# xDeepFM forward pass: linear term, two-layer CIN, deep network, 2048 rows

A Trainium2 kernel in raw Bass, and a series of changes to it. Each change is traced through the code, then its result is given.

The batch of 2048 rows is worked through as 16 tiles of 128 rows, each in four steps of eight embedding dimensions. Pool gathers the embeddings of 26 fields, the tensor engine turns them and spreads pairs of features over partitions in three PSUM slots `bc`, and seven of the thirteen pairs are spread instead by DMA from `x0_rows` into `xb`. The scalar engine squares, copies and applies the sigmoid, the vector engine multiplies each pair by `xk`, the tensor engine accumulates in `xn` and `y2`, and Pool adds the results into `sum1` and `sum2`. After the last contraction the deep network runs in four groups of 512 columns, with operands split into high and low parts, in buffers that reuse the bytes of the `cin` allocations. Counting semaphores with per-step thresholds order all engines and DMAs.

## The inputs

The reference program's inputs, by name, type and shape:

~~~text
r_dense: float32 [2048, 13]
r_sparse: int32 [2048, 26]
L0_rec_tables: float32 [26, 1250, 32]
L0_rec_lin_sparse_w: float32 [26, 1250]
L0_rec_lin_dense_w: float32 [13]
L0_rec_conv1_w: float32 [128, 676]
L0_rec_conv1_b: float32 [128]
L0_rec_conv2_w: float32 [128, 1664]
L0_rec_conv2_b: float32 [128]
L0_rec_cin_w: float32 [128, 1]
L0_rec_cin_b: float32 [1]
L0_rec_W1: float32 [845, 1024]
L0_rec_b1: float32 [1024]
L0_rec_W2: float32 [1024, 512]
L0_rec_b2: float32 [512]
L0_rec_W3: float32 [512, 256]
L0_rec_b3: float32 [256]
L0_rec_deep_w: float32 [256, 1]
L0_rec_deep_b: float32 [1]
L0_rec_bias: float32 [1]
~~~

## The kernel

This version passes the check below.

~~~python
from contextlib import ExitStack
import numpy as np
import concourse.bass as bass
from concourse import mybir
F32 = mybir.dt.float32
F32R = mybir.dt.float32r
I32 = mybir.dt.int32
ALU = mybir.AluOpType
ACT = mybir.ActivationFunctionType
AX_X = mybir.AxisListType.X
P = 128
B, M, V, D, ND = 2048, 26, 1250, 32, 13
ROW = D + 1
TILES = B // P
STEP_D = 8
STEPS = D // STEP_D
Q = STEP_D // 2
COLS = STEP_D * P
CHUNK = 512
H = 64
PAIRS = M // 2
K1 = 3
NU = PAIRS + K1
F1N, F2N, F3N = 1024, 512, 256
KD = 7
DEEP_ROWS = M * ROW + ND
LAST_E = M * ROW - (KD - 1) * P
LAST_K = LAST_E + ND
GROUPS = B // CHUNK
ACCS = [(0, m) for m in range(F1N // P)] + [(1, m) for m in range(F2N // P)] + [(2, m) for m in range(F3N // P)]
LAYER_ROWS = (KD, F1N // P, F2N // P)
HIDDEN = (F1N + F2N) // P
assert len(ACCS) % 2 == 0
PER_GROUP = 14
PART = 16
ORDER = [3, 10, 4, 0, 7, 11, 5, 1, 8, 2, 9, 12, 6]
BY_PE = (3, 4, 7, 8, 9, 10)
assert sorted(ORDER) == list(range(PAIRS))
BY_DMA = tuple(n for n in range(PAIRS) if n not in BY_PE)
STEP_WORK = (
    ("fill", (("K", 0), ("K", 1), ("K", 2))),
    ("of_last", (9, 10, 11, 12)),
    ("fill", (("T", 0), ("D", 0), ("D", 1))),
    ("first", 0),
    ("fill", (3, 4)),
    ("of_this", (0, 1, 2)),
    ("first", 1),
    ("fill", (7, 8)),
    ("of_this", (3, 4)),
    ("fill", (9, 10)),
    ("of_this", (5, 6, 7, 8)),
)
LEFT = STEP_WORK[1][1]
SL_DEEP = 2
DEEP_PARTS = range(0, 4), range(4, KD)
SLOTS = 3
PRO_FILLS = 6
DUMPS = 2
def step_fills(sl, ahead):
    fills = [use for kind, what in STEP_WORK if kind == "fill" for use in what]
    if ahead == 0 and sl == STEPS - 1:
        fills = [use for use in fills if not is_k(use)]
    if ahead == 0 and sl >= STEPS - 2:
        fills = [use for use in fills if not is_t(use)]
    if ahead == 0 or sl != SL_DEEP:
        fills = [use for use in fills if not is_d(use)]
    return fills
def is_k(use):
    return isinstance(use, tuple) and use[0] == "K"
def is_t(use):
    return isinstance(use, tuple) and use[0] == "T"
def is_d(use):
    return isinstance(use, tuple) and use[0] == "D"
def is_product(use):
    return isinstance(use, int)
def group_of(n):
    return int(2 * ORDER[n] >= PER_GROUP)
assert all(group_of(BY_PE[i]) != group_of(BY_PE[i + 1]) for i in range(0, len(BY_PE), 2))
def fill_at(sl, use, ahead):
    return sum(len(step_fills(i, ahead)) for i in range(sl)) + step_fills(sl, ahead).index(use)
def before(place, ahead):
    past = [(-1, use) for use in step_fills(STEPS - 1, 1)]
    here = [(sl, use) for sl in range(STEPS) for use in step_fills(sl, ahead)]
    return (past + here)[len(past) + place - SLOTS]
TILE_FILLS = sum(len(step_fills(sl, 1)) for sl in range(STEPS))
assert TILE_FILLS % SLOTS == 0 and PRO_FILLS % SLOTS == 0
AHEAD = 6, 14, 20
assert AHEAD[-1] <= M
def feature_pairs():
    rows = [(k, p) for k in range(K1) for p in range(P)]
    pairs = {(0, h): (h, h) for h in range(M)}
    free = [r for r in rows if r not in pairs]
    for h in range(M):
        for m in range(h + 1, M):
            pairs[free.pop(0)] = (h, m)
    return pairs
def build(nc, table, sparse, dense_t, lin_dense, pair_a, pair_b, diag_a, diag_b, w2rows, conv1_b, conv2_b,
          cin_w, scalars, W1, b1, W2, b2, W3, b3, deep_w, select, ident_f, out):
    with ExitStack() as ctx:
        def sb(name, shape, dt=F32):
            return ctx.enter_context(nc.sbuf_tensor(name, shape, dt))
        def pb(name, shape, dt=F32):
            return ctx.enter_context(nc.psum_tensor(name, shape, dt))
        def sem(name):
            return ctx.enter_context(nc.semaphore(name))
        deep_t = sb("deep_t", [P, KD, B])
        sum1 = sb("sum1", [P, B])
        sum2 = sb("sum2", [P, B])
        lin_sum = sb("lin_sum", [P, TILES])
        idf = sb("idf", [P, P])
        w_raw = [sb("w_raw0", [P, F1N // P, P])]
        bd1 = sb("bd1", [P, F1N // P])
        bd2 = sb("bd2", [P, F2N // P])
        bd3 = sb("bd3", [P, F3N // P])
        wdo = sb("wdo", [P, F3N // P])
        cw1 = sb("cw1", [P, 1])
        cwd = sb("cwd", [LAST_K, 1])
        cw2 = sb("cw2", [P, 1])
        sc3 = sb("sc3", [P, 3])
        bias_out = sb("bias_out", [P, 1])
        orow = sb("orow", [P, CHUNK])
        bias1 = sb("bias1", [P, 1])
        bias2 = sb("bias2", [P, 1])
        IDX_N = TILES * M
        def at_start(n, first_col, pattern, **sizes):
            return sum2[:, first_col:first_col + n].rearrange(pattern, **sizes)
        raw_idx = at_start(IDX_N, 0, "p (t m) -> p t m", m=M).bitcast(I32)
        field_base = at_start(IDX_N, IDX_N, "p (t m) -> p t m", m=M).bitcast(I32)
        wrapped = at_start(IDX_N, 2 * IDX_N, "p (t m) -> p t m", m=M)
        w1a = at_start(K1 * P, 3 * IDX_N, "p (k o) -> p k o", k=K1)
        w1b = at_start(K1 * P, 3 * IDX_N + K1 * P, "p (k o) -> p k o", k=K1)
        da = deep_t[0:M, 0:2, :].rearrange("p k b -> p (k b)")[:, 0:M * P]
        db = deep_t[0:M, 2:4, :].rearrange("p k b -> p (k b)")[:, 0:M * P]
        diag = deep_t[0:M, 4, 0:P]
        cin = ExitStack()
        def sc(name, shape, dt=F32):
            return cin.enter_context(nc.sbuf_tensor(name, shape, dt))
        idx_all = sc("idx_all", [P, TILES, M], I32)
        idx_stage = sc("idx_stage", [P, M], I32)
        emb = sc("emb", [P, 2 * PER_GROUP, ROW])
        halves = sc("halves", [P, D, 2, 2, PART], F32R)
        idr = sc("idr", [P, P], F32R)
        sel = sc("sel", [P, NU, P], F32R)
        w1s = sc("w1s", [P, K1, P])
        w2s = sc("w2s", [P, PAIRS, H])
        sq = [sc(f"sq{k}", [P, COLS]) for k in range(K1)]
        hp = [sc(f"hp{i}", [P, COLS]) for i in range(len(BY_PE))]
        xb = [sc(f"xb{i}", [P, COLS]) for i in range(len(BY_DMA))]
        x0t = [sc(f"x0t{i}", [P, CHUNK], F32R) for i in range(STEPS)]
        xk = [sc(f"xk{i}", [P, COLS]) for i in range(2)]
        r1 = sc("r1", [P, STEPS, CHUNK])
        r2 = sc("r2", [P, STEPS, CHUNK])
        cin.close()
        x_hi = sb("x_hi", [P, KD, CHUNK], F32R)
        x_lo = sb("x_lo", [P, KD, CHUNK], F32R)
        w_raw.append(sb("w_raw1", [P, F1N // P, P]))
        w_hi = [sb(f"w_hi{i}", [P, F1N // P, P], F32R) for i in range(2)]
        w_lo = [sb(f"w_lo{i}", [P, F1N // P, P], F32R) for i in range(2)]
        h_raw = [sb(f"h_raw{i}", [P, CHUNK]) for i in range(2)]
        h_hi = sb("h_hi", [P, HIDDEN, CHUNK], F32R)
        h_lo = sb("h_lo", [P, HIDDEN, CHUNK], F32R)
        h3 = sb("h3", [P, F3N // P, B])
        bc = [pb(f"bc{i}", [P, COLS]) for i in range(SLOTS)]
        xn = pb("xn", [P, CHUNK])
        y2 = pb("y2", [P, CHUNK])
        x0_rows = nc.dram_tensor("x0_rows", (TILES, M * ROW, P), F32, kind="Internal").ap()
        idx_loaded = sem("idx_loaded")
        sel_loaded = sem("sel_loaded")
        w1_loaded = sem("w1_loaded")
        w2_loaded = sem("w2_loaded")
        deep_loaded = sem("deep_loaded")
        end_loaded = sem("end_loaded")
        w_loaded = [sem(f"w_loaded{i}") for i in range(2)]
        iota_done = sem("iota_done")
        idx_step = sem("idx_step")
        w1_step = sem("w1_step")
        pads_cleared = sem("pads_cleared")
        sel_rounded = sem("sel_rounded")
        bias_summed = sem("bias_summed")
        idx_staged = sem("idx_staged")
        pool_held = sem("pool_held")
        sp_held = sem("sp_held")
        gathered = sem("gathered")
        high_made = sem("high_made")
        low_made = sem("low_made")
        lin_done = sem("lin_done")
        x0t_copied = sem("x0t_copied")
        deep_copied = sem("deep_copied")
        dumped = sem("dumped")
        spread = [sem(f"spread{i}") for i in range(len(BY_DMA))]
        filled = sem("filled")
        squared = sem("squared")
        multiplied = sem("multiplied")
        contracted = sem("contracted")
        k_contracted = sem("k_contracted")
        xk_made = sem("xk_made")
        xn_read = sem("xn_read")
        y2_read = sem("y2_read")
        r1_step = sem("r1_step")
        r2_step = sem("r2_step")
        acc_ready = sem("acc_ready")
        w_high = sem("w_high")
        w_low = sem("w_low")
        x_high = sem("x_high")
        x_low = sem("x_low")
        h_high = sem("h_high")
        h_low = sem("h_low")
        act_done = sem("act_done")
        out_ready = sem("out_ready")
        row_ready = sem("row_ready")
        stored = sem("stored")
        ALL_STEPS = TILES * STEPS
        def filled_by(t, sl, use, ahead):
            return t * TILE_FILLS + (PRO_FILLS + fill_at(sl, use, ahead) + 1)
        def slot_of(sl, use, ahead):
            return fill_at(sl, use, ahead) % SLOTS
        def squared_by(s, k):
            return s * K1 + (K1 + k + 1)
        def multiplied_by(s, n):
            return s * PAIRS + (n + 1)
        def contracted_by(s, n):
            return s * PAIRS + (n + 1)
        def k_contracted_by(s, c):
            return s * 2 + (2 + c + 1)
        def product(n):
            return hp[BY_PE.index(n)] if n in BY_PE else xb[BY_DMA.index(n)]
        GATHERED = 16 * M
        FOLDS = 2
        SUMS = STEPS - 1 + FOLDS
        def part_view(i, c):
            return halves[:, c:D:2, :, i, 0:PER_GROUP].rearrange("p (s q) g m -> p s q g m", q=Q)
        def numbers(c):
            return emb[:, :, 0:D].rearrange("p (g m) (s c q) -> p c s q g m", m=PER_GROUP, c=2, q=Q)[:, c, :, :, :, :]
        def over_tiles(eng, tile):
            tile(0, True, 2)
            with eng.Fori(1, TILES - 2) as t:
                tile(t, False, 2)
            tile(TILES - 2, False, 1)
            tile(TILES - 1, False, 0)
        N_ACC = len(ACCS)
        def over_groups(eng, group):
            group(0, True, False)
            with eng.Fori(1, GROUPS - 1) as g:
                group(g, False, False)
            group(GROUPS - 1, False, True)
        X_AFTER = {F1N // P + i: range(2 * i, min(2 * i + 2, KD)) for i in range(-(-KD // 2))}
        def x_tile(k):
            return slice(0, LAST_K if k == KD - 1 else P)
        def weights_by(g, a):
            return g * (16 * N_ACC // 2) + 16 * (a // 2 + 1)
        block = ctx.enter_context(nc.Block())
        SEL_LOADED, W1_LOADED, W2_LOADED, DEEP_LOADED, END_LOADED = 48, 80, 48, 64, 112
        @block.sync
        def _(sp):
            sp.dma_start(raw_idx, sparse.rearrange("(t p) m -> p t m", p=P)).then_inc(idx_loaded, 16)
            sp.dma_start(idf[:, :], ident_f).then_inc(sel_loaded, 16)
            for i in range(2):
                half = slice(i * NU // 2, (i + 1) * NU // 2)
                sp.dma_start(hp[i][:, :].rearrange("p (u o) -> p u o", o=P), select[:, half, :]).then_inc(sel_loaded, 16)
            for dst, src in ((bias1[:, :], conv1_b.rearrange("(p o) -> p o", o=1)), (w1a, pair_a), (w1b, pair_b),
                             (da, diag_a), (db, diag_b)):
                sp.dma_start(dst, src).then_inc(w1_loaded, 16)
            sp.dma_start(w2s[:, :, :], w2rows).then_inc(w2_loaded, 16)
            for c in range(2):
                sp.dma_start(bias2[H * c:H * c + H, :], conv2_b[H:2 * H].rearrange("(p o) -> p o", o=1)).then_inc(w2_loaded, 16)
            for dst, src in ((deep_t[LAST_E:LAST_K, KD - 1, :], dense_t),
                             (bd1[:, :], b1), (bd2[:, :], b2), (bd3[:, :], b3)):
                sp.dma_start(dst, src).then_inc(deep_loaded, 16)
            for dst, src in ((wdo[:, :], deep_w),
                             (cw1[0:H, :], cin_w[0:H, :]), (cw1[H:P, :], cin_w[0:H, :]),
                             (cw2[0:H, :], cin_w[H:2 * H, :]),
                             (cw2[H:P, :], cin_w[H:2 * H, :]),
                             (cwd[:, :], lin_dense.rearrange("(p o) -> p o", o=1)),
                             (sc3[:, :], scalars)):
                sp.dma_start(dst, src).then_inc(end_loaded, 16)
            def load_weights(a):
                layer, m = ACCS[a]
                sp.dma_start(w_raw[a % 2][:, 0:LAYER_ROWS[layer], :], (W1, W2, W3)[layer][m]).then_inc(w_loaded[a % 2], 16)
            load_weights(0)
            def hold():
                sp.sem_inc(sp_held, 1)
            def dump(t):
                sp.wait_ge(deep_copied, t * 2 + 2)
                hold()
                cols = bass.ds(t * P, P)
                sp.dma_start(x0_rows[bass.ds(t, 1), 0:(KD - 1) * P, :].rearrange("t (k p) b -> p (t k) b", p=P),
                             deep_t[:, 0:KD - 1, cols]).then_inc(dumped, 16)
                sp.dma_start(x0_rows[bass.ds(t, 1), (KD - 1) * P:M * ROW, :].rearrange("t p b -> p (t b)"),
                             deep_t[0:LAST_E, KD - 1, cols]).then_inc(dumped, 16)
            def await_dump(t):
                sp.wait_ge(dumped, t * (16 * DUMPS) + 16 * DUMPS)
                hold()
            def spread_by_dma(t, sl, i):
                for f in range(2):
                    first = (2 * ORDER[BY_DMA[i]] + f) * ROW + sl * STEP_D
                    row = x0_rows[bass.ds(t, 1), first:first + STEP_D, :].rearrange("t d b -> t (d b)")
                    sp.dma_start(xb[i][H * f:H * f + H, :], row.to_broadcast([H, COLS])).then_inc(spread[i], 16)
            def tile(t, is_first, ahead):
                for sl in range(STEPS):
                    s = t * STEPS + sl
                    if sl == SL_DEEP + 1 and ahead > 0:
                        dump(t + 1)
                    for i, n in enumerate(BY_DMA):
                        if not (is_first and sl == 0):
                            sp.wait_ge(contracted, contracted_by(s - 1, n))
                            hold()
                        spread_by_dma(t, sl, i)
                if ahead > 0:
                    await_dump(t + 1)
            dump(0)
            await_dump(0)
            over_tiles(sp, tile)
            sp.wait_ge(contracted, ALL_STEPS * PAIRS)
            load_weights(1)
            def deep_group(g, is_first, is_last):
                for a in range(N_ACC):
                    if not (is_last and a + 2 >= N_ACC):
                        sp.wait_ge(w_low, g * N_ACC + (a + 1))
                        hold()
                        load_weights((a + 2) % N_ACC)
            over_groups(sp, deep_group)
            sp.wait_ge(row_ready, GROUPS)
            sp.dma_start(out.rearrange("(g n) -> g n", n=CHUNK),
                         orow[0:32 * (GROUPS - 1) + 1:32, :]).then_inc(stored, 16)
            sp.wait_ge(stored, 16)
        @block.gpsimd
        def _(pool):
            nc.gpsimd.iota(field_base, [[0, TILES], [V, M]], base=0, channel_multiplier=0).then_inc(iota_done, 1)
            nc.gpsimd.memset(halves[:, :, :, :, :].bitcast(F32), 0.0).then_inc(pads_cleared, 1)
            nc.gpsimd.memset(emb[:, M:2 * PER_GROUP, :], 0.0).then_inc(pads_cleared, 1)
            def hold():
                pool.sem_inc(pool_held, 1)
            def stage(t):
                hold()
                nc.gpsimd.tensor_copy(idx_stage[:, :], idx_all[:, bass.ds(t, 1), :].rearrange("p a m -> p (a m)")).then_inc(idx_staged, 1)
                pool.wait_ge(idx_staged, t + 1)
                hold()
            def gather(fields):
                for m in fields:
                    nc.gpsimd.indirect_dma_start(
                        out=emb[:, m, :], out_offset=None, in_=table,
                        in_offset=bass.IndirectOffsetOnAxis(ap=idx_stage[:, m:m + 1], axis=0)).then_inc(gathered, 16)
            def make_low(t):
                pool.wait_ge(high_made, t * 2 + 2)
                for c in range(2):
                    nc.gpsimd.tensor_tensor(part_view(1, c), numbers(c), part_view(0, c), ALU.subtract).then_inc(low_made, 1)
            def add_up(t, sl, r, step, read, each, out_sum):
                s = t * STEPS + sl
                pool.wait_ge(read, s * each + each)
                if sl > 1:
                    pool.wait_ge(step, t * SUMS + (sl - 1))
                nc.gpsimd.tensor_tensor(r[:, 0, :], r[:, 0, :], r[:, sl, :], ALU.add).then_inc(step, 1)
                if sl == STEPS - 1:
                    pool.wait_ge(step, t * SUMS + (STEPS - 1))
                    nc.gpsimd.tensor_tensor(r[:, 0, 0:2 * P], r[:, 0, 0:2 * P], r[:, 0, 2 * P:4 * P], ALU.add).then_inc(step, 1)
                    pool.wait_ge(step, t * SUMS + STEPS)
                    nc.gpsimd.tensor_tensor(out_sum[:, bass.ds(t * P, P)], r[:, 0, 0:P], r[:, 0, P:2 * P], ALU.add).then_inc(step, 1)
            pool.wait_ge(idx_step, 4)
            stage(0)
            gather(range(M))
            make_low(0)
            def free_emb(t, dense_turned):
                pool.wait_ge(filled, dense_turned)
                pool.wait_ge(lin_done, t + 1)
                pool.wait_ge(low_made, t * 2 + 2)
                stage(t + 1)
            free_emb(0, 3)
            gather(range(AHEAD[2]))
            def tile(t, is_first, ahead):
                if not is_first:
                    add_up(t - 1, STEPS - 1, r2, r2_step, y2_read, 1, sum2)
                if ahead > 0:
                    gather(range(AHEAD[2], M))
                add_up(t, 1, r1, r1_step, xn_read, 2, sum1)
                if ahead > 0:
                    make_low(t + 1)
                add_up(t, 2, r1, r1_step, xn_read, 2, sum1)
                add_up(t, 1, r2, r2_step, y2_read, 1, sum2)
                if ahead > 1:
                    free_emb(t + 1, filled_by(t, SL_DEEP, ("D", 1), ahead))
                    gather(range(AHEAD[0]))
                add_up(t, 3, r1, r1_step, xn_read, 2, sum1)
                if ahead > 1:
                    gather(range(AHEAD[0], AHEAD[1]))
                add_up(t, 2, r2, r2_step, y2_read, 1, sum2)
                if ahead > 1:
                    gather(range(AHEAD[1], AHEAD[2]))
            over_tiles(pool, tile)
            add_up(TILES - 1, STEPS - 1, r2, r2_step, y2_read, 1, sum2)
        @block.vector
        def _(dve):
            dve.wait_ge(idx_loaded, 16)
            nc.vector.tensor_scalar(wrapped, raw_idx, 0.0, float(V), ALU.is_lt, ALU.mult).then_inc(idx_step, 1)
            dve.wait_ge(idx_step, 1)
            nc.vector.tensor_tensor(wrapped, wrapped, raw_idx, ALU.add).then_inc(idx_step, 1)
            dve.wait_ge(idx_step, 2)
            nc.vector.tensor_scalar(wrapped, wrapped, 0.0, float(V - 1), ALU.max, ALU.min).then_inc(idx_step, 1)
            dve.wait_ge(idx_step, 3)
            dve.wait_ge(iota_done, 1)
            nc.vector.tensor_tensor(idx_all[:, :, :], wrapped, field_base, ALU.add).then_inc(idx_step, 1)
            dve.wait_ge(w1_loaded, W1_LOADED)
            nc.vector.tensor_tensor(da, da, db, ALU.add).then_inc(w1_step, 1)
            dve.wait_ge(w1_step, 1)
            nc.vector.tensor_reduce(diag, da.rearrange("p (m o) -> p o m", o=P), AX_X, ALU.add).then_inc(w1_step, 1)
            nc.vector.tensor_tensor(w1s[:, :, :], w1a, w1b, ALU.add).then_inc(w1_step, 1)
            dve.wait_ge(w1_step, 3)
            nc.vector.tensor_scalar(w1s[:, :, :], w1s[:, :, :], 0.5, None, ALU.mult).then_inc(w1_step, 1)
            dve.wait_ge(w1_step, 4)
            nc.vector.tensor_scalar(diag, diag, -0.5, None, ALU.mult).then_inc(w1_step, 1)
            dve.wait_ge(w1_step, 5)
            nc.vector.tensor_scalar(w1s[0:M, 0, :], w1s[0:M, 0, :], 4.0, None, ALU.mult).then_inc(w1_step, 1)
            dve.wait_ge(w1_step, 6)
            nc.vector.tensor_tensor(w1s[0:M, 0, :], w1s[0:M, 0, :], diag, ALU.add).then_inc(w1_step, 1)
            dve.wait_ge(end_loaded, END_LOADED)
            nc.vector.tensor_reduce(bias_out[:, :], sc3[:, :], AX_X, ALU.add).then_inc(bias_summed, 1)
            def sum_linear(t):
                dve.wait_ge(gathered, t * GATHERED + GATHERED)
                nc.vector.tensor_reduce(lin_sum[:, bass.ds(t, 1)], emb[:, 0:M, D], AX_X, ALU.add).then_inc(lin_done, 1)
            sum_linear(0)
            def tile(t, is_first, ahead):
                for sl in range(STEPS):
                    s = t * STEPS + sl
                    start = is_first and sl == 0
                    for n in range(PAIRS):
                        if n == 0:
                            dve.wait_ge(xk_made, s * 2 + 2)
                        if n in BY_PE:
                            dve.wait_ge(filled, filled_by(t, sl, n, ahead))
                            if not start:
                                dve.wait_ge(contracted, contracted_by(s - 1, n))
                            x = bc[slot_of(sl, n, ahead)]
                        else:
                            i = BY_DMA.index(n)
                            dve.wait_ge(spread[i], s * 32 + 32)
                            x = xb[i]
                        nc.vector.tensor_tensor(product(n)[:, :], x[:, :], xk[sl % 2][:, :], ALU.mult).then_inc(multiplied, 1)
                        if n == 8 and sl == 1 and ahead > 0:
                            sum_linear(t + 1)
            over_tiles(dve, tile)
            def lower_x(g, k):
                dve.wait_ge(x_high, g * KD + (k + 1))
                rows = x_tile(k)
                nc.vector.tensor_tensor(x_lo[rows, k, :], deep_t[rows, k, bass.ds(g * CHUNK, CHUNK)], x_hi[rows, k, :],
                                        ALU.subtract).then_inc(x_low, 1)
            def lower_w(g, a):
                dve.wait_ge(w_high, g * N_ACC + (a + 1))
                ks = slice(0, LAYER_ROWS[ACCS[a % N_ACC][0]])
                nc.vector.tensor_tensor(w_lo[a % 2][:, ks, :], w_raw[a % 2][:, ks, :], w_hi[a % 2][:, ks, :],
                                        ALU.subtract).then_inc(w_low, 1)
            for k in range(KD):
                lower_x(0, k)
            lower_w(0, 0)
            dve.wait_ge(r1_step, TILES * SUMS)
            dve.wait_ge(r2_step, TILES * SUMS)
            def deep_group(g, is_first, is_last):
                for a in range(N_ACC):
                    if not (is_last and a == N_ACC - 1):
                        lower_w(g, a + 1)
                    if a < HIDDEN:
                        dve.wait_ge(h_high, g * HIDDEN + (a + 1))
                        nc.vector.tensor_tensor(h_lo[:, a, :], h_raw[a % 2][:, :], h_hi[:, a, :], ALU.subtract).then_inc(h_low, 1)
                    if a in X_AFTER and not is_last:
                        for k in X_AFTER[a]:
                            lower_x(g + 1, k)
            over_groups(dve, deep_group)
        @block.tensor
        def _(pe):
            def turn_x0(slot, sl):
                for q in range(Q):
                    d = sl * STEP_D + 2 * q
                    last = nc.tensor.matmul(bc[slot][:, q * P:(q + 1) * P],
                                            halves[:, d:d + 2, :, :, :].rearrange("p c g i m -> p (c g i m)"),
                                            idr[:, :], start=True, stop=True)
                last.then_inc(filled, 1)
            def turn_deep(slot, ks):
                rows = emb[:, 0:M, :].rearrange("p m e -> p (m e)")
                for at, k in enumerate(ks):
                    n = min(P, M * ROW - k * P)
                    last = nc.tensor.transpose(bc[slot][0:n, at * P:(at + 1) * P], rows[:, k * P:k * P + n], idf[:, :])
                last.then_inc(filled, 1)
            def spread_pair(n, slot, x):
                for c in range(2):
                    first = H * c + (H // 2) * group_of(n)
                    rows = slice(first, first + H // 2)
                    last = nc.tensor.matmul(bc[slot][:, c * CHUNK:(c + 1) * CHUNK], sel[rows, ORDER[n], :], x[rows, :],
                                            start=True, stop=True)
                last.then_inc(filled, 1)
            def spread_sum(k, slot, x):
                for c in range(2):
                    rows = slice(H * c, H * c + H)
                    last = nc.tensor.matmul(bc[slot][:, c * CHUNK:(c + 1) * CHUNK], sel[rows, PAIRS + k, :], x[rows, :],
                                            start=True, stop=True)
                last.then_inc(filled, 1)
            def contract_k(c):
                cols = slice(c * CHUNK, (c + 1) * CHUNK)
                for k in range(K1):
                    last = nc.tensor.matmul(xn[:, :], w1s[:, k, :], sq[k][:, cols], start=(k == 0), stop=(k == K1 - 1))
                last.then_inc(k_contracted, 1)
            def contract(n):
                src = product(n)
                for c in range(2):
                    last = nc.tensor.matmul(y2[H * c:H * c + H, :], w2s[:, ORDER[n], :], src[:, c * CHUNK:(c + 1) * CHUNK],
                                            start=(n == 0), stop=(n == PAIRS - 1))
                last.then_inc(contracted, 1)
            def slot_free(t, sl, use, is_first, ahead):
                place = fill_at(sl, use, ahead)
                if is_first and place < SLOTS:
                    pe.wait_ge(squared, place + 1)
                    return
                at, held = before(place, ahead)
                s = t * STEPS + at
                if is_product(held):
                    pe.wait_ge(multiplied, multiplied_by(s, held))
                elif is_k(held):
                    pe.wait_ge(squared, squared_by(s, held[1]))
                elif is_t(held):
                    pe.wait_ge(x0t_copied, s + 3)
                else:
                    pe.wait_ge(deep_copied, t * 2 + (3 + held[1]))
            def fill(t, sl, use, ahead):
                slot = slot_of(sl, use, ahead)
                s = t * STEPS + sl
                if is_product(use):
                    spread_pair(use, slot, x0t[sl])
                elif is_k(use):
                    if use[1] == 0:
                        pe.wait_ge(x0t_copied, s + 2)
                    spread_sum(use[1], slot, x0t[(sl + 1) % STEPS])
                elif is_t(use):
                    if sl == 2:
                        pe.wait_ge(low_made, t * 2 + 4)
                    turn_x0(slot, (sl + 2) % STEPS)
                else:
                    turn_deep(slot, DEEP_PARTS[use[1]])
            pe.wait_ge(sel_rounded, 3)
            pe.wait_ge(low_made, 2)
            turn_x0(0, 0)
            turn_x0(1, 1)
            turn_deep(2, range(KD))
            for k in range(K1):
                pe.wait_ge(x0t_copied, min(k + 1, 2))
                if k == 2:
                    pe.wait_ge(deep_copied, 2)
                spread_sum(k, k, x0t[0])
            pe.wait_ge(w1_step, 7)
            pe.wait_ge(squared, K1)
            contract_k(0)
            pe.wait_ge(xn_read, 1)
            contract_k(1)
            pe.wait_ge(w2_loaded, W2_LOADED)
            pe.wait_ge(deep_loaded, DEEP_LOADED)
            def tile(t, is_first, ahead):
                for sl in range(STEPS):
                    s = t * STEPS + sl
                    start = is_first and sl == 0
                    final = ahead == 0 and sl == STEPS - 1
                    there = step_fills(sl, ahead)
                    for kind, what in STEP_WORK:
                        if kind == "fill":
                            uses = [use for use in what if use in there]
                            for use in uses:
                                if is_product(use):
                                    slot_free(t, sl, use, is_first, ahead)
                            for use in uses:
                                if not is_product(use):
                                    slot_free(t, sl, use, is_first, ahead)
                                fill(t, sl, use, ahead)
                        elif kind == "of_last" and not start:
                            for n in what:
                                pe.wait_ge(multiplied, multiplied_by(s - 1, n))
                                contract(n)
                        elif kind == "of_this":
                            if what[0] == 0 and not start:
                                pe.wait_ge(y2_read, s)
                            for n in what:
                                pe.wait_ge(multiplied, multiplied_by(s, n))
                                contract(n)
                        elif kind == "first" and not final:
                            if what == 0:
                                pe.wait_ge(squared, squared_by(s, K1 - 1))
                            pe.wait_ge(xn_read, s * 2 + (2 + what))
                            contract_k(what)
                    if final:
                        for n in LEFT:
                            pe.wait_ge(multiplied, multiplied_by(s, n))
                            contract(n)
            over_tiles(pe, tile)
            def deep_group(g, is_first, is_last):
                for a, (layer, m) in enumerate(ACCS):
                    pe.wait_ge(w_high, g * N_ACC + (a + 1))
                    pe.wait_ge(w_low, g * N_ACC + (a + 1))
                    if not (is_first and a < 2):
                        pe.wait_ge(act_done, g * N_ACC + (a - 1))
                    rows = LAYER_ROWS[layer]
                    for k in range(rows):
                        part = x_tile(k) if layer == 0 else slice(0, P)
                        if layer == 0:
                            hi, lo, at = x_hi, x_lo, k
                            if m == 0:
                                pe.wait_ge(x_high, g * KD + (k + 1))
                                pe.wait_ge(x_low, g * KD + (k + 1))
                        else:
                            hi, lo, at = h_hi, h_lo, (layer - 1) * (F1N // P) + k
                            if m == 0:
                                pe.wait_ge(h_high, g * HIDDEN + (at + 1))
                                pe.wait_ge(h_low, g * HIDDEN + (at + 1))
                        for i, (w, x) in enumerate(((w_hi, hi), (w_lo, hi), (w_hi, lo))):
                            last = nc.tensor.matmul(bc[a % 2][:, 0:CHUNK], w[a % 2][part, k, :], x[part, at, :],
                                                    start=(k == 0 and i == 0), stop=(k == rows - 1 and i == 2))
                    last.then_inc(acc_ready, 1)
            over_groups(pe, deep_group)
            pe.wait_ge(end_loaded, END_LOADED)
            pe.wait_ge(xn_read, ALL_STEPS * 2)
            pe.wait_ge(r1_step, TILES * SUMS)
            pe.wait_ge(r2_step, TILES * SUMS)
            pe.wait_ge(lin_done, TILES)
            terms = [(cw1[:, :], sum1[:, :]), (cw2[:, :], sum2[:, :]), (cwd[:, :], deep_t[0:LAST_K, KD - 1, :])]
            terms += [(wdo[:, k:k + 1], h3[:, k, :]) for k in range(F3N // P)]
            for n, (w, x) in enumerate(terms):
                if n == 3:
                    pe.wait_ge(act_done, GROUPS * N_ACC)
                for g in range(GROUPS):
                    nc.tensor.matmul(xn[32 * g:32 * g + 1, 0:CHUNK], w, x[:, g * CHUNK:(g + 1) * CHUNK],
                                     start=(n == 0), stop=False, skip_group_check=True)
            for c in range(CHUNK // P):
                for g in range(GROUPS):
                    t = g * (CHUNK // P) + c
                    last = nc.tensor.matmul(xn[32 * g:32 * g + 1, c * P:(c + 1) * P], lin_sum[:, t:t + 1], idf[:, :],
                                            start=False, stop=True, skip_group_check=True)
            last.then_inc(out_ready, 1)
        @block.scalar
        def _(act):
            act.wait_ge(sel_loaded, SEL_LOADED)
            nc.scalar.activation(idr[:, :], idf[:, :], ACT.Copy).then_inc(sel_rounded, 1)
            for i in range(2):
                half = slice(i * NU // 2, (i + 1) * NU // 2)
                nc.scalar.activation(sel[:, half, :], hp[i][:, :].rearrange("p (u o) -> p u o", o=P), ACT.Copy).then_inc(sel_rounded, 1)
            act.wait_ge(w1_loaded, W1_LOADED)
            nc.scalar.activation(xk[0][:, 0:1], bias1[:, :], ACT.Sigmoid)
            def make_high(t):
                act.wait_ge(gathered, t * GATHERED + GATHERED)
                for c in range(2):
                    nc.scalar.activation(part_view(0, c), numbers(c), ACT.Copy).then_inc(high_made, 1)
            def copy_x0(slot, sl):
                nc.scalar.activation(x0t[sl][:, :], bc[slot][:, 0:CHUNK], ACT.Copy).then_inc(x0t_copied, 1)
            def copy_deep(slot, t, ks, at):
                cols = bass.ds(t * P, P)
                src = bc[slot][:, at * P:(at + len(ks)) * P].rearrange("p (k b) -> p k b", b=P)
                return nc.scalar.activation(deep_t[:, ks[0]:ks[-1] + 1, cols], src, ACT.Copy)
            def copy_deep_last(slot, t, at):
                cols = bass.ds(t * P, P)
                nc.scalar.activation(deep_t[0:LAST_E, KD - 1, cols], bc[slot][0:LAST_E, at * P:(at + 1) * P],
                                     ACT.Copy).then_inc(deep_copied, 1)
            def square(k, slot):
                nc.scalar.activation(sq[k][:, :], bc[slot][:, :], ACT.Square).then_inc(squared, 1)
            def read_xn(slot, sl, c):
                cols = slice(c * CHUNK, (c + 1) * CHUNK)
                nc.scalar.activation(xk[slot][0:H, cols], xn[0:H, :], ACT.Sigmoid, bias=bias1[0:H, :])
                nc.scalar.activation(xk[slot][H:P, cols], xn[0:H, :], ACT.Sigmoid, bias=bias1[0:H, :]).then_inc(xk_made, 1)
                nc.scalar.activation(r1[H * c:H * c + H, sl, :], xn[H:P, :], ACT.Sigmoid, bias=bias1[H:P, :]).then_inc(xn_read, 1)
            def read_y2(s, sl):
                act.wait_ge(contracted, s * PAIRS + PAIRS)
                nc.scalar.activation(r2[:, sl, :], y2[:, :], ACT.Sigmoid, bias=bias2[:, :]).then_inc(y2_read, 1)
            act.wait_ge(pads_cleared, 2)
            make_high(0)
            for i in range(2):
                act.wait_ge(filled, i + 1)
                copy_x0(i, i)
            act.wait_ge(filled, 3)
            act.wait_ge(w1_step, 7)
            copy_deep(2, 0, range(KD - 1), 0).then_inc(deep_copied, 1)
            copy_deep_last(2, 0, KD - 1)
            for k in range(K1):
                act.wait_ge(filled, 3 + k + 1)
                square(k, k)
            for c in range(2):
                act.wait_ge(k_contracted, c + 1)
                read_xn(0, 0, c)
            act.wait_ge(w2_loaded, W2_LOADED)
            def tile(t, is_first, ahead):
                for sl in range(STEPS):
                    s = t * STEPS + sl
                    start = is_first and sl == 0
                    there = step_fills(sl, ahead)
                    for kind, what in STEP_WORK:
                        if kind == "fill":
                            for use in what:
                                if is_k(use) and use in there:
                                    act.wait_ge(filled, filled_by(t, sl, use, ahead))
                                    act.wait_ge(k_contracted, k_contracted_by(s - 1, 1))
                                    square(use[1], slot_of(sl, use, ahead))
                                if is_t(use) and use in there:
                                    act.wait_ge(filled, filled_by(t, sl, use, ahead))
                                    copy_x0(slot_of(sl, use, ahead), (sl + 2) % STEPS)
                                if is_d(use) and use in there:
                                    act.wait_ge(filled, filled_by(t, sl, use, ahead))
                                    if use[1] == 0:
                                        copy_deep(slot_of(sl, use, ahead), t + 1, DEEP_PARTS[0], 0).then_inc(deep_copied, 1)
                                    else:
                                        copy_deep(slot_of(sl, use, ahead), t + 1, DEEP_PARTS[1][:-1], 0)
                                        copy_deep_last(slot_of(sl, use, ahead), t + 1, KD - 1 - DEEP_PARTS[1][0])
                        elif kind == "of_last" and not start:
                            if sl == 1 and not is_first:
                                act.wait_ge(r2_step, t * SUMS)
                            read_y2(s - 1, (sl - 1) % STEPS)
                        elif kind == "first" and ("K", 0) in there:
                            act.wait_ge(k_contracted, k_contracted_by(s, what))
                            if what == 0:
                                act.wait_ge(multiplied, s * PAIRS + 1)
                                if sl == STEPS - 1:
                                    act.wait_ge(r1_step, (t + 1) * SUMS)
                            read_xn((sl + 1) % 2, (sl + 1) % STEPS, what)
                            if what == 1 and sl == 1 and ahead > 0:
                                make_high(t + 1)
            over_tiles(act, tile)
            def upper_x(g, k):
                rows = x_tile(k)
                nc.scalar.activation(x_hi[rows, k, :], deep_t[rows, k, bass.ds(g * CHUNK, CHUNK)],
                                     ACT.Copy).then_inc(x_high, 1)
            def upper_w(g, a):
                act.wait_ge(w_loaded[a % 2], weights_by(g, a))
                ks = slice(0, LAYER_ROWS[ACCS[a % N_ACC][0]])
                nc.scalar.activation(w_hi[a % 2][:, ks, :], w_raw[a % 2][:, ks, :], ACT.Copy).then_inc(w_high, 1)
            act.wait_ge(deep_loaded, DEEP_LOADED)
            read_y2(ALL_STEPS - 1, STEPS - 1)
            upper_w(0, 0)
            for k in range(KD):
                upper_x(0, k)
            act.wait_ge(r1_step, TILES * SUMS)
            act.wait_ge(r2_step, TILES * SUMS)
            def deep_group(g, is_first, is_last):
                for a, (layer, m) in enumerate(ACCS):
                    base = g * N_ACC
                    if not (is_last and a == N_ACC - 1):
                        if not (is_first and a == 0):
                            act.wait_ge(acc_ready, base + a)
                        upper_w(g, a + 1)
                    act.wait_ge(acc_ready, base + (a + 1))
                    bias = (bd1, bd2, bd3)[layer][:, m:m + 1]
                    if a >= HIDDEN:
                        nc.scalar.activation(h3[:, m, bass.ds(g * CHUNK, CHUNK)], bc[a % 2][:, 0:CHUNK], ACT.Tanh,
                                             bias=bias).then_inc(act_done, 1)
                    else:
                        if not (is_first and a < 2):
                            act.wait_ge(h_low, g * HIDDEN + (a - 1))
                        nc.scalar.activation(h_raw[a % 2][:, :], bc[a % 2][:, 0:CHUNK], ACT.Tanh, bias=bias).then_inc(act_done, 1)
                        act.wait_ge(act_done, base + (a + 1))
                        nc.scalar.activation(h_hi[:, a, :], h_raw[a % 2][:, :], ACT.Copy).then_inc(h_high, 1)
                    if a in X_AFTER and not is_last:
                        for k in X_AFTER[a]:
                            upper_x(g + 1, k)
            over_groups(act, deep_group)
            act.wait_ge(bias_summed, 1)
            act.wait_ge(out_ready, 1)
            for g in range(GROUPS):
                r = slice(32 * g, 32 * g + 1)
                nc.scalar.activation(orow[r, :], xn[r, 0:CHUNK], ACT.Identity, bias=bias_out[r, :]).then_inc(row_ready, 1)
def kernel(r_dense, r_sparse, L0_rec_tables, L0_rec_lin_sparse_w, L0_rec_lin_dense_w, L0_rec_conv1_w,
           L0_rec_conv1_b, L0_rec_conv2_w, L0_rec_conv2_b, L0_rec_cin_w, L0_rec_cin_b, L0_rec_W1, L0_rec_b1,
           L0_rec_W2, L0_rec_b2, L0_rec_W3, L0_rec_b3, L0_rec_deep_w, L0_rec_deep_b, L0_rec_bias):
    import concourse.bacc as _bacc
    from concourse import mybir as _mybir
    from concourse.bass_utils import run_bass_kernel_spmd as _run
    f = np.asarray
    table = np.concatenate([f(L0_rec_tables).reshape(M * V, D), f(L0_rec_lin_sparse_w).reshape(M * V, 1)], axis=1)
    conv1 = f(L0_rec_conv1_w)
    w1t = np.concatenate([conv1.T, np.zeros((1, P), np.float32)])
    row_a = np.full((P, K1), M * M)
    row_b = np.full((P, K1), M * M)
    select = np.zeros((2, 2, 2, PART, NU, P), np.float32)
    for (k, p), (h, m) in feature_pairs().items():
        row_a[p, k] = h * M + m
        if m != h:
            row_b[p, k] = m * M + h
        for field in (h, m):
            select[:, field // PER_GROUP, :, field % PER_GROUP, PAIRS + k, p] = 1
    for j in range(PAIRS):
        for p in range(P):
            field = 2 * j + p // H
            select[:, field // PER_GROUP, :, field % PER_GROUP, j, p] = 1
    by_field = conv1.reshape(P, M, M)
    w2 = f(L0_rec_conv2_w)[H:].reshape(H, H, PAIRS, 2).transpose(3, 1, 2, 0).reshape(P, PAIRS, H)
    deep1 = np.zeros((KD * P, F1N), np.float32)
    deep1[:M * ROW].reshape(M, ROW, F1N)[:, :D] = f(L0_rec_W1)[:M * D].reshape(M, D, F1N)
    deep1[M * ROW:DEEP_ROWS] = f(L0_rec_W1)[M * D:]
    def by_tile(w):
        return w.reshape(-1, P, w.shape[1] // P, P).transpose(2, 1, 0, 3)
    ins = {
        "table": table, "sparse": f(r_sparse), "dense_t": f(r_dense).T, "lin_dense": np.concatenate([np.zeros(LAST_E, np.float32), f(L0_rec_lin_dense_w)]),
        "pair_a": w1t[row_a], "pair_b": w1t[row_b],
        "diag_a": by_field.transpose(1, 2, 0).reshape(M, M * P), "diag_b": by_field.transpose(2, 1, 0).reshape(M, M * P),
        "w2rows": w2, "conv1_b": f(L0_rec_conv1_b),
        "conv2_b": f(L0_rec_conv2_b), "cin_w": f(L0_rec_cin_w),
        "scalars": np.tile(np.concatenate([f(L0_rec_cin_b), f(L0_rec_deep_b), f(L0_rec_bias)]), (P, 1)),
        "W1": by_tile(deep1), "b1": f(L0_rec_b1).reshape(-1, P).T, "W2": by_tile(f(L0_rec_W2)), "b2": f(L0_rec_b2).reshape(-1, P).T, "W3": by_tile(f(L0_rec_W3)),
        "b3": f(L0_rec_b3).reshape(-1, P).T, "deep_w": f(L0_rec_deep_w).reshape(-1, P).T,
        "select": select.reshape(P, NU, P), "ident_f": np.eye(P, dtype=np.float32),
    }
    nc = _bacc.Bacc("TRN2", target_bir_lowering=False, num_devices=1)
    arrays, args = {}, []
    for name, a in ins.items():
        a = np.ascontiguousarray(a)
        arrays[name] = a
        args.append(nc.dram_tensor(name, a.shape, _mybir.dt.from_np(a.dtype), kind="ExternalInput").ap())
    args.append(nc.dram_tensor("result", (B,), _mybir.dt.float32, kind="ExternalOutput").ap())
    build(nc, *args)
    r = _run(nc, [arrays], core_ids=[0])
    return r.results[0]["result"]
~~~

## The check

Each version is built for the chip and then run in the instruction-level simulator with its race detector on. The run must end, and the outputs must be finite and agree with the reference within bounds. A version can fail by a data race (a PSUM bank conflict among them), a semaphore race, a deadlock, NaN or inf, wrong values, a read of memory that it has not written, or a refusal by the build. The simulator fills memory that was never written with NaN and refuses most reads of bytes that still belong to an earlier tile.

## Change 1, to the kernel above

~~~diff
--- before.py
+++ after.py
@@ -27,6 +27,10 @@
 LAST_E = M * ROW - (KD - 1) * P
 LAST_K = LAST_E + ND
 GROUPS = B // CHUNK
+QUARTER = P // 4
+PAIR_ROWS = ((1, slice(QUARTER, 3 * QUARTER)), (0, slice(0, QUARTER)), (0, slice(3 * QUARTER, P)))
+def second_of_pair(p):
+    return int(QUARTER <= p < 3 * QUARTER)
 ACCS = [(0, m) for m in range(F1N // P)] + [(1, m) for m in range(F2N // P)] + [(2, m) for m in range(F3N // P)]
 LAYER_ROWS = (KD, F1N // P, F2N // P)
 HIDDEN = (F1N + F2N) // P
@@ -291,10 +295,10 @@
                 sp.wait_ge(dumped, t * (16 * DUMPS) + 16 * DUMPS)
                 hold()
             def spread_by_dma(t, sl, i):
-                for f in range(2):
+                for f, parts in PAIR_ROWS:
                     first = (2 * ORDER[BY_DMA[i]] + f) * ROW + sl * STEP_D
                     row = x0_rows[bass.ds(t, 1), first:first + STEP_D, :].rearrange("t d b -> t (d b)")
-                    sp.dma_start(xb[i][H * f:H * f + H, :], row.to_broadcast([H, COLS])).then_inc(spread[i], 16)
+                    sp.dma_start(xb[i][parts, :], row.to_broadcast([parts.stop - parts.start, COLS])).then_inc(spread[i], 16)
             def tile(t, is_first, ahead):
                 for sl in range(STEPS):
                     s = t * STEPS + sl
@@ -431,7 +435,7 @@
                             x = bc[slot_of(sl, n, ahead)]
                         else:
                             i = BY_DMA.index(n)
-                            dve.wait_ge(spread[i], s * 32 + 32)
+                            dve.wait_ge(spread[i], s * (16 * len(PAIR_ROWS)) + 16 * len(PAIR_ROWS))
                             x = xb[i]
                         nc.vector.tensor_tensor(product(n)[:, :], x[:, :], xk[sl % 2][:, :], ALU.mult).then_inc(multiplied, 1)
                         if n == 8 and sl == 1 and ahead > 0:
@@ -776,10 +780,11 @@
             select[:, field // PER_GROUP, :, field % PER_GROUP, PAIRS + k, p] = 1
     for j in range(PAIRS):
         for p in range(P):
-            field = 2 * j + p // H
+            field = 2 * j + second_of_pair(p)
             select[:, field // PER_GROUP, :, field % PER_GROUP, j, p] = 1
     by_field = conv1.reshape(P, M, M)
-    w2 = f(L0_rec_conv2_w)[H:].reshape(H, H, PAIRS, 2).transpose(3, 1, 2, 0).reshape(P, PAIRS, H)
+    by_pair = f(L0_rec_conv2_w)[H:].reshape(H, H, PAIRS, 2)
+    w2 = np.stack([by_pair[:, p % H, :, second_of_pair(p)].T for p in range(P)])
     deep1 = np.zeros((KD * P, F1N), np.float32)
     deep1[:M * ROW].reshape(M, ROW, F1N)[:, :D] = f(L0_rec_W1)[:M * D].reshape(M, D, F1N)
     deep1[M * ROW:DEEP_ROWS] = f(L0_rec_W1)[M * D:]
~~~

The change gives the second feature of each pair the middle 64 partitions and the first feature the two outer quarters, filling each xb buffer by three DMAs. Two things are to be checked: whether PAIR_ROWS, select and w2 name the same feature and the same row of xk on every partition, and whether the wait on spread[i] covers all three DMAs of step s.

`PAIR_ROWS` writes feature 1 of a pair to partitions 32–95 and feature 0 to 0–31 and 96–127. `second_of_pair(p)` is 1 exactly on 32–95, and both `select` and `w2` use it, so products from `bc` and from `xb` follow one layout. `read_xn` writes the sigmoid of `xn[0:H, :]` into both halves of `xk`, so partition p carries row p % 64, the index that `by_pair[:, p % H, :, second_of_pair(p)]` takes. Feature 0 meets rows 0–31 and 32–63, and feature 1 meets rows 32–63 and 0–31. Each of the 64 × 2 combinations of row and feature occurs once, so the contraction over 128 partitions is complete.

Each step issues three DMAs into `xb[i]`, each adding 16 to `spread[i]`. The wait is s * 48 + 48, which is every increment of steps 0 to s. The sync engine issues step s + 1 into that buffer only after `contracted_by(s, n)`, which follows the product behind this wait. No later DMA can add to the count early, so reaching it means all 128 partitions have landed.

Verdict: it passes the check.

Result: the version passed the check.

## Change 2, to the kernel above

~~~diff
--- before.py
+++ after.py
@@ -118,17 +118,19 @@
         cw2 = sb("cw2", [P, 1])
         sc3 = sb("sc3", [P, 3])
         bias_out = sb("bias_out", [P, 1])
-        orow = sb("orow", [P, CHUNK])
         bias1 = sb("bias1", [P, 1])
         bias2 = sb("bias2", [P, 1])
         IDX_N = TILES * M
         def at_start(n, first_col, pattern, **sizes):
             return sum2[:, first_col:first_col + n].rearrange(pattern, **sizes)
+        def weights_at_start(first_col):
+            return sum1[:, first_col:first_col + K1 * P].rearrange("p (k o) -> p k o", k=K1)
         raw_idx = at_start(IDX_N, 0, "p (t m) -> p t m", m=M).bitcast(I32)
         field_base = at_start(IDX_N, IDX_N, "p (t m) -> p t m", m=M).bitcast(I32)
         wrapped = at_start(IDX_N, 2 * IDX_N, "p (t m) -> p t m", m=M)
-        w1a = at_start(K1 * P, 3 * IDX_N, "p (k o) -> p k o", k=K1)
-        w1b = at_start(K1 * P, 3 * IDX_N + K1 * P, "p (k o) -> p k o", k=K1)
+        w1a = weights_at_start(0)
+        w1b = weights_at_start(K1 * P)
+        idx_all = at_start(IDX_N, B - IDX_N, "p (t m) -> p t m", m=M).bitcast(I32)
         da = deep_t[0:M, 0:2, :].rearrange("p k b -> p (k b)")[:, 0:M * P]
         db = deep_t[0:M, 2:4, :].rearrange("p k b -> p (k b)")[:, 0:M * P]
         diag = deep_t[0:M, 4, 0:P]
@@ -153,6 +155,7 @@
         cin.close()
         x_hi = sb("x_hi", [P, KD, CHUNK], F32R)
         x_lo = sb("x_lo", [P, KD, CHUNK], F32R)
+        orow = sb("orow", [P, CHUNK])
         w_raw.append(sb("w_raw1", [P, F1N // P, P]))
         w_hi = [sb(f"w_hi{i}", [P, F1N // P, P], F32R) for i in range(2)]
         w_lo = [sb(f"w_lo{i}", [P, F1N // P, P], F32R) for i in range(2)]
@@ -190,6 +193,8 @@
         spread = [sem(f"spread{i}") for i in range(len(BY_DMA))]
         filled = sem("filled")
         squared = sem("squared")
+        sq_lowered = sem("sq_lowered")
+        w1_split = sem("w1_split")
         multiplied = sem("multiplied")
         contracted = sem("contracted")
         k_contracted = sem("k_contracted")
~~~

The change adds a line that binds idx_all to the last columns of sum2, places w1a and w1b in sum1, moves orow behind cin.close(), and declares two semaphores. Two things are to be checked: whether stage reads each row of idx_all before add_up writes those columns of sum2, and whether all use of the cin bytes under orow and the buffers after it ends before their first writes.

After the new `idx_all = at_start(...)`, the unchanged line `idx_all = sc("idx_all", [P, TILES, M], I32)` rebinds the name. The vector engine's index sum and `stage` use that `cin` buffer, so no index lies in columns 1632–2047 of `sum2` for `add_up` to overwrite. `w1a` and `w1b` occupy columns 0–767 of `sum1`, and their read raises `w1_step` among the seven increments that the tensor engine awaits before `contract_k(0)`. `add_up` into `sum1` waits for `xn_read`, which follows that contraction.

`orow` takes 2048 bytes after `x_lo`, moving the later buffers over other `cin` bytes. The buffers allocated after `cin.close()` total 120832 bytes against `cin`'s 125528. `w_raw1` is loaded after `contracted` reaches 832, and `upper_w(0, 0)` and `upper_x` follow `read_y2`, which waits for the same 832. By then the matmuls, the products and `low_made` at 32 are behind. The vector engine writes `x_lo` and `w_lo` after `x_high` and `w_high`. Pool's use of `r1` and `r2` ends before `h3`, since the scalar engine waits for both step counts at 80. `orow` is written after `out_ready`. The two new semaphores appear in no wait.

Verdict: it passes the check.

Result: the version passed the check.

## Change 3, on top of change 1

~~~diff
--- before.py
+++ after.py
@@ -780,11 +780,10 @@
             select[:, field // PER_GROUP, :, field % PER_GROUP, PAIRS + k, p] = 1
     for j in range(PAIRS):
         for p in range(P):
-            field = 2 * j + second_of_pair(p)
+            field = 2 * j + p // H
             select[:, field // PER_GROUP, :, field % PER_GROUP, j, p] = 1
     by_field = conv1.reshape(P, M, M)
-    by_pair = f(L0_rec_conv2_w)[H:].reshape(H, H, PAIRS, 2)
-    w2 = np.stack([by_pair[:, p % H, :, second_of_pair(p)].T for p in range(P)])
+    w2 = f(L0_rec_conv2_w)[H:].reshape(H, H, PAIRS, 2).transpose(3, 1, 2, 0).reshape(P, PAIRS, H)
     deep1 = np.zeros((KD * P, F1N), np.float32)
     deep1[:M * ROW].reshape(M, ROW, F1N)[:, :D] = f(L0_rec_W1)[:M * D].reshape(M, D, F1N)
     deep1[M * ROW:DEEP_ROWS] = f(L0_rec_W1)[M * D:]
~~~

The change computes select with p // H and w2 with the transpose and reshape by halves, while spread_by_dma keeps writing xb by PAIR_ROWS. Two things are to be checked: whether select and w2 assign the same feature to each partition for the BY_PE products, and whether each partition of xb[i] holds the feature whose weights w2 has on that partition.

`select` sets `field = 2 * j + p // H`, so partitions 0–63 receive feature 2j and 64–127 feature 2j + 1. In `w2`, `transpose(3, 1, 2, 0)` puts the member of the pair outermost, and the reshape gives partition 64 * member + row. The two agree, and `xk` carries row p % 64, so the six `BY_PE` products meet their own weights.

`xb[i]` is filled by `PAIR_ROWS`: feature 2j + 1 on partitions 32–95, and feature 2j on 0–31 and 96–127. Partitions 0–31 and 64–95 match `w2`. On 32–63 the buffer holds feature 2j + 1 while `w2` has the weights of 2j, and on 96–127 it holds 2j against the weights of 2j + 1. For rows 32–63 of `xk` the two features of the pair are exchanged.

This touches 64 partitions in each of the seven `BY_DMA` pairs, 448 of the 1664 rows contracted into `y2`. The wait still asks for all 48 increments per step, so ordering is intact and the run ends. The wrong sums pass through the sigmoid into `sum2`, and `cw2` carries them into every result.

Verdict: it gives wrong values.

Result: the version gave wrong values.

~~~text
output 0 (2048,): relative error 4.014e-02 (under 2e-2 is asked for); farthest at (536,): -13.638591766357422 for -11.912492752075195
~~~
